# A change to a kernel

A Trainium2 kernel in Tile for eight cores. Each change is traced through the code before it is run; then its result is given, and at the end why.

## The inputs

From the reference program:

~~~python
kernel_name = 'mk_prb_d1_jaxref_r8_b21353'
~~~

The reference program's inputs, by name, type and shape, before any split over the cores:

~~~text
L0_attn_x: bfloat16 [1, 1024, 256]
L0_attn_Wqkv: bfloat16 [256, 768]
L0_attn_Wproj: bfloat16 [256, 256]
L0_attn_lambda_q1: bfloat16 [8]
L0_attn_lambda_k1: bfloat16 [8]
L0_attn_lambda_q2: bfloat16 [8]
L0_attn_lambda_k2: bfloat16 [8]
L0_ffn_w_gating: bfloat16 [2, 256, 1024]
L0_ffn_w_linear: bfloat16 [1024, 256]
~~~

## The kernel

This version passes the check below.

~~~python
import math
import concourse.bass as bass
from concourse import mybir
BF = mybir.dt.bfloat16
F32 = mybir.dt.float32
U16 = mybir.dt.uint16
U32 = mybir.dt.uint32
ACT = mybir.ActivationFunctionType
OP = mybir.AluOpType
AX = mybir.AxisListType
LAMBDA_INIT = 0.8 - 0.6 * math.exp(-0.3 * (2 - 1))
EPS = 1e-5
ALL8 = ("core_a", "core_b", "hbm")
C_GELU = math.sqrt(2.0 / math.pi)
TMIN = 2.0 ** -6
SC = 1.0 / math.sqrt(8.0)
KR = 1.0 / (1.0 - LAMBDA_INIT) ** 2
def max_guarded(nc, tc, cp, wp, pp, every_x, wqkv_sb, wproj_sb, every_y, nlam, nhalf, ident, out):
    V = nc.vector
    G = nc.gpsimd
    dnf = cp.tile([128, 8, 256], BF, name="dnf")
    w_h = cp.tile([128, 2, 2, 8], BF, name="w_h")
    wv_h = cp.tile([128, 2, 16], BF, name="wv_h")
    qk_h = cp.tile([8, 2, 1024], BF, name="qk_h")
    v_h = cp.tile([128, 8, 16], BF, name="v_h")
    a_t = cp.tile([128, 8, 16], F32, name="a_t")
    a_h = cp.tile([128, 2, 8, 16], F32, name="a_h")
    df = cp.tile([128, 8, 16], F32, name="dfg")
    sq = cp.tile([128, 8, 16], F32, name="sqg")
    ss = cp.tile([128, 8], F32, name="ssg")
    rr = cp.tile([128, 8], F32, name="rrg")
    dn_h = cp.tile([128, 8, 16], BF, name="dn_h")
    dn_i = cp.tile([128, 256], BF, name="dn_i")
    fo_i = cp.tile([128, 256], F32, name="fo_i")
    pfa = cp.tile([128, 8, 256], F32, name="pfa")
    foa = cp.tile([128, 8, 256], BF, name="foa")
    with tc.For_i(0, 16, 1) as h:
        for c in range(2):
            G.tensor_copy(out=wv_h[:, c, :], in_=wqkv_sb[:, c, bass.ds(h * 16 + 512, 16)])
        pv = pp.tile([128, 8, 16], F32, name="pv", tag="A", bufs=1)
        for r in range(8):
            for c in range(2):
                nc.tensor.matmul(pv[:, r, :], lhsT=every_x[:, r, c, :], rhs=wv_h[:, c, :], start=(c == 0), stop=(c == 1))
        V.tensor_copy(out=v_h[:], in_=pv[:])
        with tc.For_i(0, 2, 1) as t:
            for c in range(2):
                for k in range(2):
                    G.tensor_copy(out=w_h[:, c, k, :], in_=wqkv_sb[:, c, bass.ds(h * 8 + t * 256 + k * 128, 8)])
            for k in range(2):
                ps = pp.tile([8, 1024], F32, name="ps", tag="S", bufs=3)
                for n in range(2):
                    for c in range(2):
                        nc.tensor.matmul(ps[:, n * 512:(n + 1) * 512], lhsT=w_h[:, c, k, :], rhs=every_x[:, 4 * n:4 * n + 4, c, :],
                                         start=(c == 0), stop=(c == 1))
                V.tensor_copy(out=qk_h[:, k, :], in_=ps[:])
            for i in range(8):
                w = (i + 1) * 128
                ps = pp.tile([128, 1024], F32, name="ps", tag="S", bufs=3)
                for c0 in range(0, w, 512):
                    c1 = min(w, c0 + 512)
                    nc.tensor.matmul(ps[:, c0:c1], lhsT=qk_h[:, 0, i * 128:w], rhs=qk_h[:, 1, c0:c1], start=True, stop=True)
                sc = wp.tile([128, 1024], F32, name="sc", tag="sc", bufs=2)
                nc.scalar.copy(out=sc[:, 0:w], in_=ps[:, 0:w])
                G.affine_select(out=sc[:, i * 128:w], in_=sc[:, i * 128:w], compare_op=OP.is_ge, fill=-3.0e38,
                                base=0, pattern=[[-1, 128]], channel_multiplier=1)
                mx = wp.tile([128, 1], F32, name="mx", tag="mx", bufs=2)
                V.tensor_reduce(out=mx[:], in_=sc[:, 0:w], axis=AX.X, op=OP.max)
                nm = wp.tile([128, 1], F32, name="nm", tag="nm", bufs=2)
                V.tensor_scalar(out=nm[:], in0=mx[:], scalar1=-SC, scalar2=None, op0=OP.mult)
                pe = wp.tile([128, 1024], BF, name="pe", tag="pe", bufs=2)
                nc.scalar.activation(out=pe[:, 0:w], in_=sc[:, 0:w], func=ACT.Exp, scale=SC, bias=nm[:])
                den = wp.tile([128, 1], F32, name="den", tag="den", bufs=2)
                V.reduce_sum(out=den[:], in_=pe[:, 0:w], axis=AX.X)
                V.reciprocal(out=den[:], in_=den[:])
                pt = pp.tile([128, 8, 128], BF, name="ptg", tag="B", bufs=1)
                for j in range(i + 1):
                    nc.tensor.transpose(out=pt[:, j, :], in_=pe[:, j * 128:(j + 1) * 128], identity=ident[:])
                ptg = wp.tile([128, 8, 128], BF, name="pts", tag="pts", bufs=2)
                V.tensor_copy(out=ptg[:, 0:i + 1, :], in_=pt[:, 0:i + 1, :])
                ao = pp.tile([128, 16], F32, name="ao", tag="A", bufs=1)
                for j in range(i + 1):
                    nc.tensor.matmul(ao[:], lhsT=ptg[:, j, :], rhs=v_h[:, j, :], start=(j == 0), stop=(j == i))
                V.tensor_scalar(out=a_t[:, i, :], in0=ao[:], scalar1=den[:], scalar2=None, op0=OP.mult)
            G.tensor_copy(out=a_h[:, bass.ds(t, 1), :, :], in_=a_t[:].unsqueeze(1))
        V.scalar_tensor_tensor(out=df[:], in0=a_h[:, 1], scalar=nlam[:], in1=a_h[:, 0], op0=OP.mult, op1=OP.add)
        V.tensor_tensor(out=sq[:], in0=df[:], in1=df[:], op=OP.mult)
        V.reduce_sum(out=ss[:], in_=sq[:], axis=AX.X)
        V.tensor_scalar(out=ss[:], in0=ss[:], scalar1=KR / 16.0, scalar2=KR * EPS, op0=OP.mult, op1=OP.add)
        G.tensor_tensor(out=rr[:], in0=ss[:], in1=nhalf[:, 0:8], op=OP.pow)
        V.tensor_tensor(out=dn_h[:], in0=df[:], in1=rr[:].unsqueeze(2).to_broadcast([128, 8, 16]), op=OP.mult)
        G.tensor_copy(out=dnf[:, :, bass.ds(h * 16, 16)], in_=dn_h[:])
    with tc.For_i(0, 8, 1) as i:
        G.tensor_copy(out=dn_i[:].unsqueeze(1), in_=dnf[:, bass.ds(i, 1), :])
        pd = pp.tile([128, 2, 128], BF, name="pdg", tag="B", bufs=1)
        for c in range(2):
            nc.tensor.transpose(out=pd[:, c, :], in_=dn_i[:, c * 128:(c + 1) * 128], identity=ident[:])
        dT = wp.tile([128, 2, 128], BF, name="dTg", tag="dTg", bufs=2)
        V.tensor_copy(out=dT[:], in_=pd[:])
        pf = pp.tile([128, 256], F32, name="pfg", tag="A", bufs=1)
        for c in range(2):
            nc.tensor.matmul(pf[:], lhsT=dT[:, c, :], rhs=wproj_sb[:, c, :], start=(c == 0), stop=(c == 1))
        V.tensor_copy(out=fo_i[:], in_=pf[:])
        G.tensor_copy(out=pfa[:, bass.ds(i, 1), :], in_=fo_i[:].unsqueeze(1))
    V.tensor_tensor(out=foa[:], in0=pfa[:], in1=every_y[:], op=OP.add)
    nc.sync.dma_start(out=out[0].rearrange("(n p) f -> p n f", p=128), in_=foa[:])
def input_shard_spec():
    return {
        "L0_attn_x": (None, ALL8, None),
        "L0_ffn_w_gating": (None, None, ALL8),
        "L0_ffn_w_linear": (ALL8, None),
    }
def kernel(tc, ins, outs):
    nc = tc.nc
    x = ins["L0_attn_x"]
    wqkv = ins["L0_attn_Wqkv"]
    wproj = ins["L0_attn_Wproj"]
    wg = ins["L0_ffn_w_gating"]
    wl = ins["L0_ffn_w_linear"]
    out = outs[0]
    with (
        tc.sbuf_pool(name="cst", bufs=1) as cp,
        tc.sbuf_pool(name="wrk", bufs=3) as wp,
        tc.psum_pool(name="ps", bufs=2) as pp,
    ):
        V = nc.vector
        G = nc.gpsimd
        x_sb = cp.tile([128, 256], BF, name="x_sb")
        nc.sync.dma_start(out=x_sb[:], in_=x[0])
        wqkv_sb = cp.tile([128, 2, 768], BF, name="wqkv_sb")
        wqkv_v = wqkv.rearrange("(t p) f -> p t f", p=128)
        nc.scalar.dma_start(out=wqkv_sb[:, :, 0:512], in_=wqkv_v[:, :, 0:512])
        nc.sync.dma_start(out=wqkv_sb[:, :, 512:768], in_=wqkv_v[:, :, 512:768])
        wcat = cp.tile([128, 768], BF, name="wcat")
        nc.sync.dma_start(
            out=wcat[:, 0:512].rearrange("p (g t f) -> p g t f", g=2, t=2),
            in_=wg.rearrange("g (t p) f -> p g t f", p=128),
        )
        nc.sync.dma_start(out=wcat[:, 512:768], in_=wl[:, :])
        lam_sb = cp.tile([128, 4, 8], BF, name="lam_sb")
        for i, nm in enumerate(["L0_attn_lambda_q1", "L0_attn_lambda_q2", "L0_attn_lambda_k1", "L0_attn_lambda_k2"]):
            nc.sync.dma_start(out=lam_sb[:, i, :], in_=ins[nm][:].partition_broadcast(128))
        wproj_sb = cp.tile([128, 2, 256], BF, name="wproj_sb")
        nc.sync.dma_start(out=wproj_sb[:], in_=wproj.rearrange("(t p) f -> p t f", p=128))
        ident = cp.tile([128, 128], BF, name="ident")
        G.memset(ident[:], 0.0)
        G.affine_select(out=ident[:], in_=ident[:], compare_op=OP.not_equal, fill=1.0,
                        base=0, pattern=[[-1, 128]], channel_multiplier=1)
        nhalf = cp.tile([128, 16], F32, name="nhalf")
        G.memset(nhalf[:], -0.5)
        v_sb = cp.tile([128, 8, 2, 17], BF, name="v_sb")
        V.memset(v_sb[:], 1.0)
        epsln = cp.tile([128, 1], F32, name="epsln")
        V.memset(epsln[:], EPS)
        epsr = cp.tile([128, 1], F32, name="epsr")
        V.memset(epsr[:], KR * EPS)
        qkT = cp.tile([128, 2, 1024], BF, name="qkT")
        wga = cp.tile([128, 8, 256], BF, name="wga")
        wua = cp.tile([128, 8, 256], BF, name="wua")
        wda = cp.tile([128, 8, 256], BF, name="wda")
        every_y = cp.tile([128, 8, 256], BF, name="every_y")
        every_x = cp.tile([128, 8, 2, 128], BF, name="every_x")
        recs = cp.tile([128, 32], F32, name="recs")
        ones = cp.tile([128, 1], BF, name="ones")
        V.memset(ones[:], 1.0)
        bad = cp.tile([1, 1], mybir.dt.int32, name="bad")
        oks = cp.tile([1, 8, 32], F32, name="oks")
        groups = [[0, 1, 2, 3], [4, 5, 6], [7]]
        steps = [2, 4, 4, 4, 4, 4, 4, 4, 4, 2]
        dall = [cp.tile([128, len(g) * 2, 128], BF, name=f"dall{i}") for i, g in enumerate(groups)]
        with (
            tc.collective(
                replica_groups=[list(range(8))],
                shared_outs=[qkT[:], v_sb[:], every_x[:], wga[:], wua[:], wda[:], every_y[:]] + [oks[:]] + [d[:] for d in dall],
                sems=8 + len(groups),
            ) as cc,
            tc.manual_schedule(),
        ):
            sqk, sv, sy, sg, su_, sdn, sok, sx = cc.sems[0:8]
            sd = cc.sems[8:]
            st = cp.tile([128, 6], F32, name="st")
            V.bn_stats(out=st[:], in_=x_sb[:])
            mv = cp.tile([128, 2], F32, name="mv")
            V.bn_aggr(out=mv[:], in_=st[:])
            std = cp.tile([128, 1], F32, name="std")
            nc.scalar.activation(out=std[:], in_=mv[:, 1:2], func=ACT.Sqrt, bias=epsln[:])
            warm = cp.tile([128, 1], F32, name="warm")
            nc.scalar.activation(out=warm[:], in_=epsln[:], func=ACT.Exp)
            rstd = cp.tile([128, 1], F32, name="rstd")
            V.reciprocal(out=rstd[:], in_=std[:])
            xnb = cp.tile([128, 256], BF, name="xnb")
            V.tensor_scalar(out=xnb[:], in0=x_sb[:], scalar1=mv[:, 0:1], scalar2=rstd[:],
                            op0=OP.subtract, op1=OP.mult)
            pt = pp.tile([128, 2, 128], BF, name="pt", tag="B", bufs=1)
            for t in range(2):
                nc.tensor.transpose(out=pt[:, t, :], in_=xnb[:, t * 128:(t + 1) * 128], identity=ident[:])
            xnT = cp.tile([128, 2, 128], BF, name="xnT")
            V.tensor_copy(out=xnT[:], in_=pt[:])
            qks = cp.tile([128, 4, 128], BF, name="qks")
            pqs = []
            for t in range(2):
                pq = pp.tile([128, 2, 128], F32, name="pq", tag="S", bufs=3)
                for k in range(2):
                    for c in range(2):
                        f0 = (2 * t + k) * 128
                        nc.tensor.matmul(pq[:, k, :], lhsT=wqkv_sb[:, c, f0:f0 + 128], rhs=xnT[:, c, :],
                                         start=(c == 0), stop=(c == 1))
                pqs.append(pq)
            pvv = pp.tile([128, 256], F32, name="pvv", tag="S", bufs=3)
            for c in range(2):
                nc.tensor.matmul(pvv[:], lhsT=xnT[:, c, :], rhs=wqkv_sb[:, c, 512:768], start=(c == 0), stop=(c == 1))
            vs = cp.tile([128, 256], BF, name="vs")
            nc.scalar.copy(out=qks[:, 0:2, :], in_=pqs[0][:])
            nc.scalar.copy(out=vs[:], in_=pvv[:])
            wqe = cp.tile([128, 768], U16, name="wqe")
            wqm = cp.tile([128, 768], BF, name="wqm")
            wqs = cp.tile([128, 768], BF, name="wqs")
            wq8 = cp.tile([128, 768], BF, name="wq8")
            V.tensor_scalar(out=wqe[:], in0=wcat[:].bitcast(U16), scalar1=0x7F80, scalar2=None, op0=OP.bitwise_and)
            V.tensor_scalar(out=wqm[:], in0=wqe[:].bitcast(BF), scalar1=TMIN, scalar2=24.0, op0=OP.max, op1=OP.mult)
            V.tensor_tensor(out=wqs[:], in0=wcat[:], in1=wqm[:], op=OP.add)
            V.tensor_copy(out=qks[:, 2:4, :], in_=pqs[1][:])
            V.tensor_tensor(out=wq8[:], in0=wqs[:], in1=wqm[:], op=OP.subtract)
            for t in range(2):
                for h in range(2):
                    m = 2 * t + h
                    cc.remote_dma_broadcast_einops(qkT[32 * m:32 * m + 8], qks[64 * h:64 * h + 64, 2 * t:2 * t + 2, :],
                                                   remote_sem=sqk, rearrange="R (S d) k b -> S d k (R b)")
            cc.remote_dma_broadcast_einops(v_sb[:, :, :, 0:16], vs[:].rearrange("p (h s d) -> p h s d", h=2, s=8),
                                           remote_sem=sv, rearrange="R p h S d -> S p R h d")
            for q, (wt, sem) in enumerate(((wga, sg), (wua, su_), (wda, sdn))):
                cc.remote_dma_broadcast_einops(wt[:], wq8[:, q * 256:(q + 1) * 256], remote_sem=sem, repeat="R p f -> S p R f")
            cc.remote_dma_broadcast_einops(every_x[:], xnT[:], remote_sem=sx, repeat="R p k f -> S p R k f")
            xn = cp.tile([128, 256], F32, name="xn")
            xe = cp.tile([128, 256], U32, name="xe")
            xm = cp.tile([128, 256], F32, name="xm")
            xs = cp.tile([128, 256], BF, name="xs")
            xq = cp.tile([128, 256], BF, name="xq")
            lp = cp.tile([128, 2, 8], F32, name="lp")
            ls = cp.tile([128, 2], F32, name="ls")
            le = cp.tile([128, 2], F32, name="le")
            nlam = cp.tile([128, 1], F32, name="nlam")
            V.tensor_tensor(out=lp[:], in0=lam_sb[:, 0:2, :], in1=lam_sb[:, 2:4, :], op=OP.mult)
            V.tensor_scalar(out=xn[:], in0=x_sb[:], scalar1=mv[:, 0:1], scalar2=rstd[:],
                            op0=OP.subtract, op1=OP.mult)
            V.reduce_sum(out=ls[:], in_=lp[:], axis=AX.X)
            nc.scalar.activation(out=le[:], in_=ls[:], func=ACT.Exp)
            V.tensor_scalar(out=xe[:], in0=xn[:].bitcast(U32), scalar1=0x7F800000, scalar2=None, op0=OP.bitwise_and)
            V.tensor_tensor(out=nlam[:], in0=le[:, 1:2], in1=le[:, 0:1], op=OP.subtract)
            V.tensor_scalar(out=xm[:], in0=xe[:].bitcast(F32), scalar1=TMIN, scalar2=24.0, op0=OP.max, op1=OP.mult)
            V.tensor_scalar(out=nlam[:], in0=nlam[:], scalar1=-LAMBDA_INIT, scalar2=None, op0=OP.add)
            V.tensor_tensor(out=xs[:], in0=xn[:], in1=xm[:], op=OP.add)
            V.tensor_tensor(out=xq[:], in0=xs[:], in1=xm[:], op=OP.subtract)
            xqT = cp.tile([128, 2, 128], BF, name="xqT")
            cc.wait_inc(sqk, 64, acquire=[qkT[:]])
            blocks = [(i, j) for i in range(8) for j in [i] + list(range(i))]
            cuts = [0]
            for n in steps:
                cuts.append(cuts[-1] + n)
            assert cuts[-1] == len(blocks)
            acc_t = {}
            first = {}
            prs = {}
            def acc_slot(i):
                key = 1 if i == 7 else 0
                if key not in acc_t:
                    acc_t[key] = pp.tile([128, 4 if key else 28, 17], F32, name=f"acc{key}", tag="A", bufs=1)
                return key, (0 if key else i * 4)
            def scores(k):
                blk = blocks[cuts[k]:cuts[k + 1]]
                sus = [pp.tile([128, 2, 4, 128], F32, name="su", tag="S", bufs=3) for _ in range(2)]
                for bi, (i, j) in enumerate(blk):
                    for p in range(2):
                        for h in range(2):
                            r = 32 * (2 * p + h)
                            nc.tensor.matmul(sus[p][:, h, bi, :], lhsT=qkT[r:r + 8, 1, j * 128:(j + 1) * 128],
                                             rhs=qkT[r:r + 8, 0, i * 128:(i + 1) * 128], start=True, stop=True)
                prs[k] = []
                for p in range(2):
                    nb = len(blk)
                    pr = wp.tile([128, 2, 4, 128], BF, name="pr", tag="pr", bufs=6)
                    nc.scalar.activation(out=pr[:, :, 0:nb, :], in_=sus[p][:, :, 0:nb, :], func=ACT.Exp, scale=SC)
                    for bi, (i, j) in enumerate(blk):
                        if i == j:
                            G.affine_select(out=pr[:, :, bi, :], in_=pr[:, :, bi, :], compare_op=OP.is_ge,
                                            fill=0.0, base=0, pattern=[[0, 2], [1, 128]], channel_multiplier=-1)
                    prs[k].append(pr)
            def values(k, p, tiles=range(8)):
                blk = blocks[cuts[k]:cuts[k + 1]]
                for bi, (i, j) in enumerate(blk):
                    if i not in tiles:
                        continue
                    key, m0 = acc_slot(i)
                    for h in range(2):
                        nc.tensor.matmul(acc_t[key][:, m0 + 2 * p + h, :], lhsT=prs[k][p][:, h, bi, :], rhs=v_sb[:, j, h, :],
                                         start=(key not in first), stop=(j == max(i - 1, 0)), skip_group_check=True)
                        first[key] = True
            def run(*lists):
                lists = [list(x) for x in lists]
                while any(lists):
                    for x in lists:
                        if x:
                            x.pop(0)()
            def norm_ops(gi, tail):
                g = groups[gi]
                n = len(g)
                key, m0 = acc_slot(g[0])
                a = acc_t[key][:, m0:m0 + 4 * n, :]
                rec = recs[:, g[0] * 4:(g[-1] + 1) * 4]
                A = wp.tile([128, n * 4, 16], F32, name="A", tag="A", bufs=2)
                Av = A[:].rearrange("p (n t h) d -> p n t (h d)", n=n, t=2)
                df = wp.tile([128, n * 2, 16], F32, name="df", tag="df", bufs=2)
                sq = wp.tile([128, n * 2, 16], F32, name="sq", tag="sq", bufs=2)
                ss = wp.tile([128, n * 2], F32, name="ss", tag="ss", bufs=2)
                rr = wp.tile([128, n * 2], F32, name="rr", tag="rr", bufs=2)
                rq = wp.tile([128, n * 2], F32, name="rq", tag="rq", bufs=2)
                drr[gi] = (df, rr)
                ops = [
                    lambda: V.reciprocal(out=rec, in_=a[:, :, 16]),
                    lambda: V.tensor_tensor(out=A[:], in0=a[:, :, 0:16],
                                            in1=rec.unsqueeze(2).to_broadcast([128, n * 4, 16]), op=OP.mult),
                    lambda: V.scalar_tensor_tensor(out=df[:].rearrange("p (n h) d -> p n (h d)", n=n), in0=Av[:, :, 1, :],
                                                   scalar=nlam[:], in1=Av[:, :, 0, :], op0=OP.mult, op1=OP.add),
                    lambda: V.tensor_tensor(out=sq[:], in0=df[:], in1=df[:], op=OP.mult),
                    lambda: V.reduce_sum(out=ss[:], in_=sq[:], axis=AX.X),
                ]
                if tail:
                    ops += [
                        lambda: nc.scalar.activation(out=rq[:], in_=ss[:], func=ACT.Sqrt, scale=KR / 16.0, bias=epsr[:]),
                        lambda: V.reciprocal(out=rr[:], in_=rq[:]),
                    ]
                else:
                    def rs():
                        V.tensor_scalar(out=ss[:], in0=ss[:], scalar1=KR / 16.0, scalar2=KR * EPS, op0=OP.mult, op1=OP.add)
                        G.tensor_tensor(out=rr[:], in0=ss[:], in1=nhalf[:, 0:n * 2], op=OP.pow)
                    ops.append(rs)
                return ops
            drr = {}
            def send(gi, tag="B"):
                df, rr = drr[gi]
                n = len(groups[gi])
                dn = wp.tile([128, n * 32], BF, name="dn", tag=f"dn{gi}", bufs=1)
                dT = wp.tile([n * 32, 128], BF, name="dT", tag=f"dT{gi}", bufs=1)
                pd = pp.tile([n * 32, 128], BF, name="pd", tag=tag, bufs=3 if tag == "S" else 1)
                def fin():
                    V.tensor_copy(out=dT[:], in_=pd[:])
                    cc.remote_dma_broadcast_einops(dall[gi][:], dT[:], remote_sem=sd[gi],
                                                   repeat="R (m d) b -> S (R d) m b", sizes={"d": 16})
                return [
                    lambda: V.tensor_tensor(out=dn[:].rearrange("p (m d) -> p m d", d=16), in0=df[:],
                                            in1=rr[:].unsqueeze(2).to_broadcast([128, n * 2, 16]), op=OP.mult),
                    lambda: nc.tensor.transpose(out=pd[:], in_=dn[:], identity=ident[:]),
                    fin,
                ]
            gu = cp.tile([128, 2, 8, 128], BF, name="gu")
            act = cp.tile([128, 1024], BF, name="act")
            actq = cp.tile([128, 1024], BF, name="actq")
            s1 = cp.tile([128, 1024], BF, name="s1")
            s2 = cp.tile([128, 1024], BF, name="s2")
            th = cp.tile([128, 1024], F32, name="th")
            ge = cp.tile([128, 1024], BF, name="ge")
            ae = cp.tile([128, 1024], U16, name="ae")
            am = cp.tile([128, 1024], BF, name="am")
            asm = cp.tile([128, 1024], BF, name="asm")
            gg = gu[:, 0].rearrange("p a b -> p (a b)")
            uu = gu[:, 1].rearrange("p a b -> p (a b)")
            def ffn_up(g, f):
                pg = pp.tile([128, 4, 128], F32, name="pg", tag="B", bufs=1)
                for hh in range(4):
                    for t in range(2):
                        nc.tensor.matmul(pg[:, hh, :],
                                         lhsT=(wua if g else wga)[:, 4 * f + hh, t * 128:(t + 1) * 128],
                                         rhs=xqT[:, t, :], start=(t == 0), stop=(t == 1))
                dst = gu[:, g, 4 * f:4 * f + 4, :]
                if g == 0:
                    V.tensor_copy(out=dst, in_=pg[:])
                else:
                    V.tensor_scalar(out=dst, in0=pg[:], scalar1=0.5, scalar2=None, op0=OP.mult)
            def gelu_a(f):
                sl = slice(f * 512, (f + 1) * 512)
                return [
                    lambda: V.tensor_tensor(out=s1[:, sl], in0=gg[:, sl], in1=gg[:, sl], op=OP.mult),
                    lambda: V.tensor_scalar(out=s1[:, sl], in0=s1[:, sl], scalar1=0.044715, scalar2=1.0, op0=OP.mult, op1=OP.add),
                    lambda: V.tensor_tensor(out=s2[:, sl], in0=s1[:, sl], in1=gg[:, sl], op=OP.mult),
                    lambda: nc.scalar.activation(out=th[:, sl], in_=s2[:, sl], func=ACT.Tanh, scale=C_GELU),
                ]
            def gelu_b(f):
                sl = slice(f * 512, (f + 1) * 512)
                return [
                    lambda: V.scalar_tensor_tensor(out=ge[:, sl], in0=th[:, sl], scalar=1.0, in1=gg[:, sl], op0=OP.add, op1=OP.mult),
                    lambda: V.tensor_tensor(out=act[:, sl], in0=ge[:, sl], in1=uu[:, sl], op=OP.mult),
                    lambda: V.tensor_scalar(out=ae[:, sl], in0=act[:, sl].bitcast(U16), scalar1=0x7F80, scalar2=None, op0=OP.bitwise_and),
                    lambda: V.tensor_scalar(out=am[:, sl], in0=ae[:, sl].bitcast(BF), scalar1=TMIN, scalar2=24.0, op0=OP.max, op1=OP.mult),
                    lambda: V.tensor_tensor(out=asm[:, sl], in0=act[:, sl], in1=am[:, sl], op=OP.add),
                    lambda: V.tensor_tensor(out=actq[:, sl], in0=asm[:, sl], in1=am[:, sl], op=OP.subtract),
                ]
            pos = []
            def ffn_down(f):
                if f == 0:
                    pos.append(pp.tile([128, 256], F32, name="po", tag="B", bufs=1))
                po = pos[0]
                for k in range(4 * f, 4 * f + 4):
                    nc.tensor.matmul(po[:], lhsT=actq[:, k * 128:(k + 1) * 128], rhs=wda[:, k, :],
                                     start=(k == 0), stop=(k == 7))
            def ffn_fin(filler):
                po = pos[0]
                ff = cp.tile([128, 256], BF, name="ff")
                V.tensor_copy(out=ff[:], in_=po[:])
                filler()
                yy = cp.tile([128, 256], BF, name="yy")
                V.tensor_tensor(out=yy[:], in0=ff[:], in1=x_sb[:], op=OP.add)
                cc.remote_dma_broadcast_einops(every_y[:], yy[:], remote_sem=sy, repeat="R p f -> S p R f")
            fos = [cp.tile([128, len(g), 256], BF, name=f"fo{gi}") for gi, g in enumerate(groups)]
            pfs = {}
            def project(gi):
                n = len(groups[gi])
                pfs[gi] = pp.tile([128, n, 256], F32, name="pf", tag="S", bufs=3)
                for ii in range(n):
                    for h in range(2):
                        nc.tensor.matmul(pfs[gi][:, ii, :], lhsT=dall[gi][:, 2 * ii + h, :], rhs=wproj_sb[:, h, :],
                                         start=(h == 0), stop=(h == 1))
            def finish(gi):
                g = groups[gi]
                V.tensor_tensor(out=fos[gi][:], in0=pfs[gi][:], in1=every_y[:, g[0]:g[-1] + 1, :], op=OP.add)
            def store(gi, eng):
                g = groups[gi]
                eng.dma_start(out=out[0, g[0] * 128:(g[-1] + 1) * 128, :].rearrange("(n p) f -> p n f", p=128), in_=fos[gi][:])
            def vals(k, tiles=range(8)):
                values(k, 0, tiles)
                values(k, 1, tiles)
            def vals(k, tiles=range(8)):
                values(k, 0, tiles)
                values(k, 1, tiles)
            scores(0)
            scores(1)
            pt2 = pp.tile([128, 2, 128], BF, name="pt2", tag="B", bufs=1)
            for t in range(2):
                nc.tensor.transpose(out=pt2[:, t, :], in_=xq[:, t * 128:(t + 1) * 128], identity=ident[:])
            V.tensor_copy(out=xqT[:], in_=pt2[:])
            scores(2)
            cc.wait_inc(sg, 16, acquire=[wga[:]])
            ffn_up(0, 0)
            cc.wait_inc(sv, 16, acquire=[v_sb[:]])
            vals(0)
            g0 = gelu_a(0)
            run(g0[:3])
            scores(3)
            g0[3]()
            vals(1)
            ffn_up(0, 1)
            g1 = gelu_a(1)
            scores(4)
            vals(2)
            n0 = norm_ops(0, False)
            run(n0[:2], g1[:2])
            cc.wait_inc(su_, 16, acquire=[wua[:]])
            b0 = gelu_b(0)
            run(g1[2:3], n0[2:3])
            ffn_up(1, 0)
            scores(5)
            g1[3]()
            vals(3)
            run(n0[3:], b0[:2])
            ffn_up(1, 1)
            scores(6)
            vals(4)
            b1 = gelu_b(1)
            run(b0[2:], b1[:2])
            cc.wait_inc(sdn, 16, acquire=[wda[:]])
            scores(7)
            vals(5)
            t0 = send(0)
            t0[0]()
            scores(8)
            t0[1]()
            vals(6)
            run(b1[2:4])
            t0[2]()
            run(b1[4:])
            ffn_down(0)
            vals(7, range(7))
            scores(9)
            n1 = norm_ops(1, False)
            run(n1[:3])
            ffn_down(1)
            vals(7, [7])
            vals(8)
            values(9, 0)
            values(9, 1)
            cc.wait_inc(sd[0], 16, acquire=[dall[0][:]])
            project(0)
            ffn_fin(n1[3])
            n2 = norm_ops(2, True)
            run(n2[:4], n1[4:])
            run(n2[4:])
            t2 = send(2, "B")
            t1 = send(1, "S")
            t2[0]()
            t1[0]()
            t2[1]()
            t1[1]()
            t2[2]()
            t1[2]()
            okc = cp.tile([128, 32], F32, name="okc")
            okq = cp.tile([128, 32], BF, name="okq")
            V.tensor_scalar(out=okc[:], in0=recs[:], scalar1=1e-30, scalar2=1e30, op0=OP.max, op1=OP.min)
            V.tensor_tensor(out=okq[:], in0=okc[:], in1=recs[:], op=OP.is_equal)
            pk = pp.tile([1, 32], F32, name="pk", tag="B", bufs=1)
            nc.tensor.matmul(pk[:], lhsT=ones[:], rhs=okq[:], start=True, stop=True)
            okn = cp.tile([1, 32], F32, name="okn")
            V.tensor_copy(out=okn[:], in_=pk[:])
            cc.remote_dma_broadcast_einops(oks[:], okn[:], remote_sem=sok, repeat="R p b -> S p R b")
            cc.wait_inc(sy, 16, acquire=[every_y[:]])
            finish(0)
            store(0, nc.sync)
            cc.wait_inc(sd[1], 16, acquire=[dall[1][:]])
            project(1)
            finish(1)
            store(1, nc.sync)
            cc.wait_inc(sd[2], 16, acquire=[dall[2][:]])
            project(2)
            finish(2)
            store(2, nc.scalar)
            cc.wait_inc(sx, 16, acquire=[every_x[:]])
            cc.wait_inc(sok, 16, acquire=[oks[:]])
            okt = cp.tile([1, 1], F32, name="okt")
            V.reduce_sum(out=okt[:], in_=oks[:].rearrange("p a b -> p (a b)"), axis=AX.X)
            V.tensor_scalar(out=bad[:], in0=okt[:], scalar1=-1.0, scalar2=32768.0, op0=OP.mult, op1=OP.add)
        nbad = nc.values_load(bad[0:1, 0:1], min_val=0, max_val=32768, skip_runtime_bounds_check_because="a count of flags")
        with tc.If(nbad > 0, preferred_fallthrough_block=False):
            max_guarded(nc, tc, cp, wp, pp, every_x, wqkv_sb, wproj_sb, every_y, nlam, nhalf, ident, out)
~~~

## The check

Each version is built for the chip and then run in the instruction-level simulator with its race detector on. The run must end, and the outputs must be finite and agree with the reference within bounds. A version can fail by a data race, a semaphore race, a deadlock, NaN or inf, wrong values, a read of memory that it has not written, or a refusal by the build. The simulator fills memory that was never written with NaN and refuses most reads of bytes that still belong to an earlier tile. Tile gives a tile its slot at its first write; tiles of one tag take their slots in the order in which the code first writes them, while other ready work may be reordered; a deadlock over slots is found when the kernel is built. The race detector takes semaphore waits and drains, with what follows from them, as order. Queue order serves between TensorE's matmuls and transposes, except in the row-tile case below; on another engine it does not order a compute instruction's write after an earlier compute instruction's read, whatever the distance. It also counts as data races, when nothing orders them, two engines on one PSUM bank and 32-partition quadrant, reads included; two matmuls from different row tiles of one tiling mode into one bank and quadrant; and two Pool instructions in which different Q7 cores both read or both write the same 16 partitions, the cores being counted from each operand's start partition. A wait on an engine's compute instruction covers its earlier compute instructions. Most reads of SBUF or PSUM bytes last written under another tensor's name are refused, padding included.

## Change 1, to the kernel above

~~~diff
--- before.py
+++ after.py
@@ -164,7 +164,7 @@
         V.memset(ones[:], 1.0)
         bad = cp.tile([1, 1], mybir.dt.int32, name="bad")
         oks = cp.tile([1, 8, 32], F32, name="oks")
-        groups = [[0, 1, 2, 3], [4, 5, 6], [7]]
+        groups = [[0, 1, 2, 3], [4, 5], [6, 7]]
         steps = [2, 4, 4, 4, 4, 4, 4, 4, 4, 2]
         dall = [cp.tile([128, len(g) * 2, 128], BF, name=f"dall{i}") for i, g in enumerate(groups)]
         with (
@@ -261,10 +261,10 @@
             first = {}
             prs = {}
             def acc_slot(i):
-                key = 1 if i == 7 else 0
+                key = 1 if i >= 6 else 0
                 if key not in acc_t:
-                    acc_t[key] = pp.tile([128, 4 if key else 28, 17], F32, name=f"acc{key}", tag="A", bufs=1)
-                return key, (0 if key else i * 4)
+                    acc_t[key] = pp.tile([128, 8 if key else 24, 17], F32, name=f"acc{key}", tag="A", bufs=1)
+                return key, (i - 6 if key else i) * 4
             def scores(k):
                 blk = blocks[cuts[k]:cuts[k + 1]]
                 sus = [pp.tile([128, 2, 4, 128], F32, name="su", tag="S", bufs=3) for _ in range(2)]
@@ -345,8 +345,9 @@
                     V.tensor_copy(out=dT[:], in_=pd[:])
                     cc.remote_dma_broadcast_einops(dall[gi][:], dT[:], remote_sem=sd[gi],
                                                    repeat="R (m d) b -> S (R d) m b", sizes={"d": 16})
+                eng = V if gi == 2 else G
                 return [
-                    lambda: V.tensor_tensor(out=dn[:].rearrange("p (m d) -> p m d", d=16), in0=df[:],
+                    lambda: eng.tensor_tensor(out=dn[:].rearrange("p (m d) -> p m d", d=16), in0=df[:],
                                             in1=rr[:].unsqueeze(2).to_broadcast([128, n * 2, 16]), op=OP.mult),
                     lambda: nc.tensor.transpose(out=pd[:], in_=dn[:], identity=ident[:]),
                     fin,
@@ -378,7 +379,7 @@
             def gelu_a(f):
                 sl = slice(f * 512, (f + 1) * 512)
                 return [
-                    lambda: V.tensor_tensor(out=s1[:, sl], in0=gg[:, sl], in1=gg[:, sl], op=OP.mult),
+                    lambda: G.tensor_tensor(out=s1[:, sl], in0=gg[:, sl], in1=gg[:, sl], op=OP.mult),
                     lambda: V.tensor_scalar(out=s1[:, sl], in0=s1[:, sl], scalar1=0.044715, scalar2=1.0, op0=OP.mult, op1=OP.add),
                     lambda: V.tensor_tensor(out=s2[:, sl], in0=s1[:, sl], in1=gg[:, sl], op=OP.mult),
                     lambda: nc.scalar.activation(out=th[:, sl], in_=s2[:, sl], func=ACT.Tanh, scale=C_GELU),
@@ -415,11 +416,16 @@
                 n = len(groups[gi])
                 pfs[gi] = pp.tile([128, n, 256], F32, name="pf", tag="S", bufs=3)
                 for ii in range(n):
+                    if gi == 2 and ii == 1:
+                        V.tensor_tensor(out=fos[gi][:, 0, :], in0=pfs[gi][:, 0, :], in1=every_y[:, 6, :], op=OP.add)
                     for h in range(2):
                         nc.tensor.matmul(pfs[gi][:, ii, :], lhsT=dall[gi][:, 2 * ii + h, :], rhs=wproj_sb[:, h, :],
                                          start=(h == 0), stop=(h == 1))
             def finish(gi):
                 g = groups[gi]
+                if gi == 2:
+                    V.tensor_tensor(out=fos[gi][:, 1, :], in0=pfs[gi][:, 1, :], in1=every_y[:, 7, :], op=OP.add)
+                    return
                 V.tensor_tensor(out=fos[gi][:], in0=pfs[gi][:], in1=every_y[:, g[0]:g[-1] + 1, :], op=OP.add)
             def store(gi, eng):
                 g = groups[gi]
@@ -466,40 +472,38 @@
             b1 = gelu_b(1)
             run(b0[2:], b1[:2])
             cc.wait_inc(sdn, 16, acquire=[wda[:]])
-            scores(7)
-            vals(5)
             t0 = send(0)
             t0[0]()
+            scores(7)
+            vals(5, range(6))
+            n1 = norm_ops(1, False)
+            run(n1[:2])
             scores(8)
             t0[1]()
+            vals(5, [6])
             vals(6)
-            run(b1[2:4])
+            run(b1[2:4], n1[2:4])
             t0[2]()
-            run(b1[4:])
+            run(b1[4:], n1[4:])
+            t1 = send(1, "S")
+            t1[0]()
             ffn_down(0)
-            vals(7, range(7))
             scores(9)
-            n1 = norm_ops(1, False)
-            run(n1[:3])
             ffn_down(1)
-            vals(7, [7])
+            vals(7)
             vals(8)
+            ffn_fin(t1[1])
+            t1[2]()
             values(9, 0)
             values(9, 1)
             cc.wait_inc(sd[0], 16, acquire=[dall[0][:]])
             project(0)
-            ffn_fin(n1[3])
             n2 = norm_ops(2, True)
-            run(n2[:4], n1[4:])
-            run(n2[4:])
+            run(n2)
+            cc.wait_inc(sd[1], 16, acquire=[dall[1][:]])
+            project(1)
             t2 = send(2, "B")
-            t1 = send(1, "S")
-            t2[0]()
-            t1[0]()
-            t2[1]()
-            t1[1]()
-            t2[2]()
-            t1[2]()
+            run(t2)
             okc = cp.tile([128, 32], F32, name="okc")
             okq = cp.tile([128, 32], BF, name="okq")
             V.tensor_scalar(out=okc[:], in0=recs[:], scalar1=1e-30, scalar2=1e30, op0=OP.max, op1=OP.min)
@@ -512,8 +516,6 @@
             cc.wait_inc(sy, 16, acquire=[every_y[:]])
             finish(0)
             store(0, nc.sync)
-            cc.wait_inc(sd[1], 16, acquire=[dall[1][:]])
-            project(1)
             finish(1)
             store(1, nc.sync)
             cc.wait_inc(sd[2], 16, acquire=[dall[2][:]])
~~~

### Trace

1. The hunks in order:
   - `groups` becomes `[[0,1,2,3],[4,5],[6,7]]`. This resizes `dall`, `fos`, and the `dn{gi}`/`dT{gi}` tiles.
   - `acc_slot`: rows 6 and 7 go to `acc1`, with 24 and 8 slots of 17 fp32. PSUM tag "A", bufs=1.
   - `send`: the `dn` product moves to Pool for groups 0 and 1.
   - `gelu_a`: the square moves to Pool.
   - `project`/`finish`: group 2 is added in two halves, one between its matmuls.
   - The main sequence is reordered: `vals(5)` is split, `send(0)`, `n1` and `send(1)` come earlier, and `ffn_fin` moves.
   - `project(1)` and its `sd[1]` wait move ahead of `send(2)`.

2. Groups and shapes. Group 1 has n=2, so `dall[1]` is [128,4,128], `dn` is [128,64], and `dT` and `pd` are [64,128]. In `"R (m d) b -> S (R d) m b"` with d=16, m is 4. Group 2 has the same shapes. Totals over groups stay at 16 slices of `dall` and 8 rows of `fos`, so SBUF does not grow. `recs` slices are 0:16, 16:24 and 24:32, so all 32 columns read by `okc` are written.

3. Accumulator indices. `acc0` is 24·17·4 = 1632 bytes and `acc1` 8·17·4 = 544, each within a 2048-byte bank. For i=5, m0=20, and +2p+h reaches 23. For i=6 m0=0, for i=7 m0=4, reaching 7. `norm_ops(1)` reads 16:24 of `acc0`; `norm_ops(2)` reads 0:8 of `acc1`. These agree.

4. Block lists. `cuts` is 0,2,6,10,14,18,22,26,30,34,36. Step 4 is (4,3),(5,5),(5,0),(5,1). Step 5 is (5,2),(5,3),(5,4),(6,6). Step 6 is (6,0)…(6,3). Step 7 is (6,4),(6,5),(7,7),(7,0). Step 8 is (7,1)…(7,4), and step 9 (7,5),(7,6). So `vals(5, range(6))` completes rows 4 and 5 and skips (6,6), and `vals(5, [6])` does exactly that block. Every block is accumulated once.

5. Do the `start` flags survive? In `acc1` the first matmul is (6,6), p=0, h=0, with `start=(key not in first)` true. The Trainium skill's PSUM page says it clears the written bits of the whole bank on those quadrants, and that later groups on disjoint columns then overwrite at first and add afterwards. Only one start is issued per accumulator, so row 7's first matmul at (7,7) overwrites and the rest add. No partial sum is cut.

6. Tag "A" slot. `acc1` is first written in `vals(5, [6])`. Its slot frees after the last reads of `acc0`, `run(n1[:2])`, namely the reciprocal and the product into `A`. Both precede it in the code, and n1[2] onward reads only SBUF. This closes.

7. Tag "pr", bufs=6, two tiles per step, hence three steps alive. At `scores(8)` steps 5, 6 and 7 hold all six. Before the change `vals(5)` preceded `scores(8)`; now `vals(5, [6])`, a reader of `prs[5]`, is written after it. Is this a slot cycle? The first write of step 8's `pr` is the Exp on the Scalar engine, and it waits for the release of step 5's tiles. That release needs the (6,6) matmuls of p=0 and p=1.

8. Following those matmuls: they sit on TensorE behind the score matmuls of step 8 and the transpose `t0[1]`. The score matmuls write two `su` tiles under tag "S", bufs=3; `su` of steps 6 and 7 are freed by Exps already ahead of the blocked one. `t0[1]` needs `dn` from Pool and tag "B", whose last `pg` was copied out in `ffn_up(1, 1)`. The (6,6) matmuls need `acc1`'s slot, that is n1[:2] on Vector, which needs `vals(5, range(6))` and nothing of step 8. No link returns to the step 8 Exp. TensorE reaches (6,6) with the Scalar engine held, so even per-engine program order has no cycle. Only an emitter that walks all engines in one strict sequence would stop here; slots are given at first write and the other engines go on with their own work, so the wait resolves. The cost is a late Exp.

9. The other "pr" tiles: `scores(9)` needs step 6's, read in `vals(6)` before it. Step 7's and 8's are read by `vals(7)` and `vals(8)` and have no successor needing them.

10. Tag "S" from here: `su` of step 9 (two), `pd` of group 1, `pf` 0, `pf` 1, `pf` 2. `pf` 0 takes a `su` slot after its Exp, `pf` 1 the other, and `pf` 2 the slot of `pd`, copied out in `t1[2]`. `pf` 0 and `pf` 1 both wait for `every_y`, and the third slot is free for `pf` 2 regardless. The largest tile is 4 KiB; 3·2 banks plus A and B make 8 banks.

11. Tag "B": `pd` 0 is read in `t0[2]` before `ffn_down(0)` first writes `po`. `po` is read in `ffn_fin`, before `pd` 2, which `run(t2)` copies out before `pk`. This closes.

12. Pool operands. `df` and `rr` are SBUF fp32, `dn` SBUF bf16; `gg` and `s1` are SBUF bf16. No PSUM operand reaches Pool. All start at partition 0 over 128 partitions, so each core keeps its own 16. `rr` is written by Pool's pow and read by Pool's product on the same core's partitions; `s1` then goes to Vector, a dependency Tile tracks. `eng` is local to each `send` call, so late binding picks the right engine.

13. Operation lists. Non-tail `norm_ops` has six entries: [:2], [2:4] and [4:] cover all, with `rs` last before `t1[0]`. The tail list has seven, run whole by `run(n2)`. b1 completes in `run(b1[4:], …)` before `ffn_down(1)`. `ffn_fin(t1[1])` performs the transpose as filler, and `t1[2]` copies and sends. Tags `df`, `rr` and `ss` have bufs=2: group 2's reuse group 0's, last read by `t0[0]`.

14. Split `project(2)`. The ii=0 pair stops, Vector reads `pfs[2][:, 0, :]`, then the ii=1 pair starts in the same 2 KiB bank. Is that a bank collision? Tile serialises two engines on one bank within a tensor, so the read is ordered between them. The start clears bits and not data. `every_y` rows 6 and 7 are read after `wait_inc(sy, 16, …)`, which precedes it in the code; `finish(2)` writes the other half before `store(2, nc.scalar)`.

15. Cross-core waits. `sd[1]` is awaited after `t1[2]` was issued on each core, and `t1` depends on no wait of another core's `t2`. `sd[2]` is awaited after `run(t2)`, and `sy` after `ffn_fin`. Each semaphore still receives one broadcast and one wait of 16. The `sd[1]` wait moved together with `project(1)`, so no reader lost its acquire.

16. Weighing: shapes, banks, slots and semaphores close. The riskiest access is the Exp of `scores(8)` into `pr` while `vals(5, [6])` is still to come; step 8 closes it, since the (6,6) matmuls are ready without step 8's Exp. If the schedule were strictly global in code order, a slot deadlock at build would be the failure. The forecast is a pass, with that as the remaining doubt.

Verdict before the run: it passes the check (chance of passing: 64 in 100).

### Result

The version passed the check.

## Why change 1 passed

A near version deadlocked:

~~~text
concourse.bass_interp.DeadlockException: Deadlock detected!
 Core 7 deadlocked waiting for Sem114 (DVE_88), sem=72 is_ge 75 in instruction I-788
 Core 7 deadlocked waiting for Sem110 (collective_9_88), sem=16 is_ge 32 in instruction I-1758
~~~

From that version to this one:

~~~diff
--- before.py
+++ after.py
@@ -517,6 +517,4 @@
             finish(0)
             store(0, nc.sync)
-            cc.wait_inc(sd[1], 16, acquire=[dall[1][:]])
-            project(1)
             finish(1)
             store(1, nc.sync)
~~~

The place where the change could most easily have broken is the count on `sd[1]`. Group 1 is sent once, by `remote_dma_broadcast_einops(dall[gi][:], dT[:], remote_sem=sd[gi]`. It is a push in which each of eight cores adds 2, so 16 arrive. A settled fact from the tools' source decides the rest: `cc.wait_inc` executes nothing by default. It declares a further gain, and later accesses of the acquired buffer wait for the total. The passing version declares 16 once, before the early `project(1)`.

The near version differs only by still having `cc.wait_inc(sd[1], 16, acquire=[dall[1][:]])` and `project(1)` after `store(0, nc.sync)`. Two declarations make 32 against 16 sent. The message says so: `collective_9_88`, `sem=16 is_ge 32`. `sd = cc.sems[8:]` makes `sd[1]` index 9, which agrees with that name. The second `project(1)` would wait for ever to read `dall[1]`, and `finish(1)` reads its `pfs[1]`. The other line, `DVE_88` at 72 against 75, is likely work behind that stalled Vector add; the message does not name the pair. Removing the two late lines keeps one announcement for one broadcast, and `finish(1)` reads the early product.

On a chip. No chip run of this version is shown, and a pass in the simulator leaves that open.

The trace in hindsight. The forecast was right. Step 15 decided it, with "The `sd[1]` wait moved together with `project(1)`".
Step 15 is also false in "Each semaphore still receives one broadcast and one wait of 16": `sqk` receives four and waits 64. The claim holds for `sd` and `sy`.
Step 4, "completes rows 4 and 5": row 4 ends with (4,3) in `vals(4)`; only row 5 ends there.
Step 13, "last read by `t0[0]`": true of `df` and `rr`; group 0's `ss` is last read in `rs`, by the pow.
Step 8 rested on a guess about how the scheduler resolves the `pr` wait. The pass settles that doubt for this build.

To carry over. When a change moves a `cc.wait_inc` with its reader, check that the old copy is gone: add up the announced counts per semaphore and compare them with what the broadcasts send.
